# A change to a kernel

A Trainium2 kernel in raw Bass. Each change is traced through the code before it is run; then its result is given, and at the end why.

## The inputs

From the reference program:

~~~python
kernel_name = 'mk_decoder_preln_d1_seqx_r8_d85b9a'
~~~

The reference program's inputs, by name, type and shape:

~~~text
x: float32 [16, 56, 128]
ctx_1024: float32 [16, 1500, 128]
fside_BxS2_0: float32 [16, 1500]
L0_attn_qkv_w: float32 [384, 128]
L0_attn_qkv_b: float32 [384]
L0_attn_proj_w: float32 [128, 128]
L0_attn_proj_b: float32 [128]
L0_xattn_Wq: float32 [128, 128]
L0_xattn_Wk: float32 [128, 128]
L0_xattn_Wv: float32 [128, 128]
L0_xattn_Wo: float32 [128, 128]
L0_ffn_Wg: float32 [128, 32]
L0_ffn_W1: float32 [32, 128, 64]
L0_ffn_W2: float32 [32, 64, 128]
L0_ffn_W3: float32 [32, 128, 64]
L0_ffn_Ws1: float32 [128, 128]
L0_ffn_Ws2: float32 [128, 128]
L0_ffn_Ws3: float32 [128, 128]
~~~

## The kernel

This version passes the check below. Parts that the changes do not touch are left out, as marked.

~~~python
from contextlib import ExitStack
import numpy as np
import concourse.bass as bass
from concourse import mybir
from concourse.alu_op_type import AluOpType as ALU
F32 = mybir.dt.float32
F16 = mybir.dt.float16
U32 = mybir.dt.uint32
ACT = mybir.ActivationFunctionType
AX = mybir.AxisListType
B, S, D, H = 16, 56, 128, 16
HD = D // H
NKEY, KT = 1500, 12
KP = NKEY // KT
T = B * S
TT = T // 128
G = 4
HG = H // G
ROWS = 98
BIG = 32768.0
TWO_BIGS = float(np.array([BIG, BIG], np.float16).view(np.float32)[0])
SQ = float(HD) ** 0.5
SCALE = 1.0 / SQ
VW = H * (HD + 1)
NE, TOPK, HE = 32, 4, 64
CAP = 4 * T * TOPK // NE
# ... lines 27 to 31 left out
HALF = T // 2
NFIRST, NREST = 4, 4 * (G - 1)
PARTS = [((0, 4), (4, B)), ((0, 4), (4, B // 2), (B // 2, B))]
SELF_ROWS = 97
# ... lines 36 to 38 left out
MISC = ["T0", "K0", "T1", "K1", "T2", "K2", "sel", "V0", "V1", "V2", "mt", "tr"]
OFFSET = {"T": 2, "K": 2, "V": 2, "s": -1, "t": -1, "m": 1}
BEFORE_LOOP = 2 * B + 1
def live(r, c):
    return not isinstance(r, int) or 0 <= 3 * r + c < B
def prep_live(r, c):
    return not isinstance(r, int) or EARLY <= 3 * r + c < B
def used(r, c, use):
    return (prep_live if use[0] in "TKV" else live)(r, c + OFFSET[use[0]])
def misc_index(r, c, use):
    if not isinstance(r, int) and c < 1:
        return misc_index(r, c + 3, use) - 3 * len(MISC)
    i = 3 * r + c if isinstance(r, int) else c
    n = BEFORE_LOOP + sum(used(0, j, u) for j in range(-2, i) for u in MISC)
    n += [u for u in MISC if used(0, i, u)].index(use)
    return n if isinstance(r, int) else n + 3 * len(MISC) * r
def batch_index(r, c, use):
    return misc_index(r, c - 2, use)
def early(r, c):
    return isinstance(r, int) and 3 * r + c < EARLY
def self_uses(j):
    return [u for u, lag in (("tr", 3), ("sel", 2)) if 0 <= j - lag < B] + ["out"] * (j == OUT_STEP)
def self_index(r, c, use):
    j = 2 * r + c if isinstance(r, int) else c
    n = sum(len(self_uses(k)) for k in range(j)) + self_uses(j).index(use)
    return n if isinstance(r, int) else n + 2 * 2 * r
def self_live(r, c):
    return not isinstance(r, int) or 0 <= 2 * r + c < B
def chunks(s):
    return [(1, 6 + 2 * s + j) if s < 9 else (2, 2 * (s - 9) + j) for j in range(2)]
def build(nc, x_d, ctx_d, bias_d, qkv_w, qkv_b, proj_w, proj_b, wq, wk, wv, wo,
          wg, w1, w2, w3, ws1, ws2, ws3, out_d):
    with ExitStack() as stack:
        sb = lambda n, s, d: stack.enter_context(nc.sbuf_tensor(n, s, d))
        sem = lambda n: stack.enter_context(nc.semaphore(n))
        ident = sb("ident", [128, 128], F32)
        identh = sb("identh", [128, 128], F16)
        grp = sb("grp", [128, G, HG], F32)
# ... lines 77 to 79 left out
        zero = sb("zero", [128, 1, 1], F32)
        ones_h = sb("ones_h", [128, 128], F16)
        before = sb("before", [128, 128], F16)
        pairsel = sb("pairsel", [64, NP, 2, HE], F16)
        expert_no = sb("expert_no", [128, NE], F32)
        wnat = sb("wnat", [128, 8, 128], F32)
# ... lines 86 to 93 stand in the diff
        xn = sb("xn", [128, TT, D], F32)
        stats = sb("stats", [128, TT, 6], F32)
        mv = sb("mv", [128, TT, 2], F32)
        veps = sb("veps", [128, TT], F32)
        rstd = sb("rstd", [128, TT], F32)
        xt1 = sb("xt1", [128, T], F16)
        xt2 = sb("xt2", [128, T], F16)
        q1 = sb("q1", [128, T], F16)
        q2 = sb("q2", [128, T], F16)
        attn = sb("attn", [128, T], F32)
        qs = sb("qs", [SELF_ROWS, B, H, S], F16)
        late = sb("late", [128, 2, T], F32)
        qd = [late[:].rearrange("p a t -> p (a t)").bitcast(F16).rearrange("p (b h q) -> p b h q", b=B, h=HG),
              sb("qd2", [128, B, HG, S], F16)[:]]
        xt32, yt = late[:, 0], late[:, 1]
        qsb = [sb(f"qsb{n}", [128, H, S], F16) for n in range(3)]
        ks = [sb(f"ks{n}", [128, G, NKEY], F16) for n in range(3)]
        kself = ks[2][:, :, 0:T]
        ctx = [sb(f"ctx{n}", [128, KT, D], F32) for n in range(3)]
        ch = [sb(f"ch{n}", [128, 2, KT, D], F16) for n in range(3)]
        ct = sb("ct", [128, 2, KT, 128], F16)
        k12 = sb("k12", [128, 2, NKEY], F16)
        v = [sb(f"v{n}", [128, KT, VW], F32) for n in range(3)]
        bcol = sb("bcol", [KP, B, KT], F32)
        bh = sb("bh", [KP, B, KT], F16)
        bh32 = sb("bh32", [KP, B, KT], F32)
        bres = sb("bres", [KP, B, KT], F32)
        brow = sb("brow", [KT, B, KP], F16)
# ... lines 122 to 124 left out
        mrow = sb("mrow", [8, 112], F16)
        mself = sb("mself", [112, B, 8], F32)
        mrow_self = sb("mrow_self", [128, 112], F16)
# ... lines 128 to 132 left out
        wh = [flat(ks[1], F16, 512, 768 * NW + 512 * n).rearrange("p (a b) -> p a b", a=4) for n in range(NW)]
        act_sb = [flat(v[0], F32, HALF, HALF * n) for n in range(2)]
        mid_sb = [flat(v[1], F32, HALF, HALF * n) for n in range(2)]
        u_sb = [flat(v[2], F32, HALF, HALF * n) for n in range(2)]
# ... lines 137 to 147 left out
        chosen_h = flat(ks[2], F16, 224).rearrange("p (j e) -> p j e", e=NE)
        gpair = flat(ks[2], F16, 448, 256).rearrange("p (j e) -> p j e", e=64)
        gt = flat(ks[2], F16, T, 1024)[0:64]
        ps = stack.enter_context(nc.psum_tensor("ps", [128, 8, 512], F32))
# ... lines 152 to 162 left out
        b_loaded = sem("b_loaded")
# ... lines 164 to 166 left out
        wt1_ok = sem("wt1_ok")
        wt2_ok = sem("wt2_ok")
        ln_step = sem("ln_step")
        rstd_ok = sem("rstd_ok")
        xn_ok = sem("xn_ok")
        xt_psum = sem("xt_psum")
# ... lines 173 to 181 stand in the diff
        qs_ok = [sem(f"qs_ok{n}") for n in range(3)]
# ... lines 183 to 189 stand in the diff
        mselfr_ok = sem("mselfr_ok")
        mself_row = sem("mself_row")
        st_done = sem("st_done")
        exp_done = sem("exp_done")
        pv_done = sem("pv_done")
        o_read = sem("o_read")
        prep_psum = sem("prep_psum")
        prep_read = {u: sem(f"prep_read{u}") for u in "TKV"}
# ... lines 198 to 238 left out
        X = ((0, 512), (512, T))
        SELF_W, CROSS_W = 0, 4
        def split_matmul(out, a1, a2, b1, b2):
            nc.tensor.matmul(out, a1, b1, start=True, stop=False)
            nc.tensor.matmul(out, a1, b2, start=False, stop=False)
            return nc.tensor.matmul(out, a2, b1, start=False, stop=True)
# ... lines 245 to 248 left out
        def use_read(r, c, use):
            if early(r, c):
                return prep_read[use[0]], 3 * (3 * r + c) + int(use[1]) + 1
# ... lines 252 to 256 left out
        def _(sp):
# ... lines 258 to 263 left out
            for n in range(2):
                sp.dma_start(bq[:, n:n + 1], qb[n]).then_inc(b_loaded, 16)
            row = lambda a: a.rearrange("(o n) -> o n", o=1)
            sp.dma_start(bv[:], row(qkv_b[256:384]).to_broadcast([S, D])).then_inc(b_loaded, 16)
            sp.dma_start(bp[:], row(proj_b).to_broadcast([128, D])).then_inc(b_loaded, 16)
            sp.dma_start(wg_sb[:], wg).then_inc(b_loaded, 16)
            sp.dma_start(bcol[:], bias_d.rearrange("b (p t) -> p b t", t=KT)).then_inc(bias_loaded, 16)
            def load_ctx(r, c):
                if not live(r, c):
                    return
                if not isinstance(r, int) or 3 * r + c >= 3:
                    sp.wait_ge(ch_ok, 3 * r + c - 2)
                else:
                    sp.wait_ge(ctx_clear, 1)
                sp.dma_start(ctx[c % 3][0:KP], ctx_d[3 * r + c].rearrange("(p t) d -> p t d", t=KT)
                             ).then_inc(ctx_loaded[c % 3], 16)
            for c in range(3):
                load_ctx(0, c)
            def query_stacks(n, k):
                a, z = PARTS[n][k]
                sp.wait_ge(qd_ok[k], 5 * n + 5 if k < 2 else 5)
                for g in range(G):
                    for row0, part in ((0, 0), (32, 0), (64, 1)):
                        sp.dma_start(qs[row0:row0 + 32, a:z, HG * g:HG * g + HG, :],
                                     qd[part][32 * g:32 * g + 32, a:z]).then_inc(qs_ok[k], 16)
            def key_stacks(r, c):
                n, b = c % 3, 3 * r + c
                for g in range(G):
                    sp.dma_start(ks[n][96:97, g, :].rearrange("o (t k) -> o t k", t=KT),
                                 brow[:, bass.ds(b, 1), :]).then_inc((rest_ok if g else first_ok)[n], 16)
                sp.wait_ge(*use_read(r, c, "K2"))
                for g in range(G):
# ... lines 296 to 344 stand in the diff
            for c in (1, 2, 3, 4):
                iteration(4, c)
            def load_experts(n, a, b_, c_):
                for k, w in enumerate((a, b_, c_)):
                    dst = wf[n][:, k, :]
                    sp.dma_start(dst.rearrange("p (e h) -> p e h", e=2) if k < 2 and len(w.shape) == 3 else dst, w
                                 ).then_inc(we_loaded[n], 16)
            sp.wait_ge(st_done, B + KT * (B - 2))
# ... lines 353 to 356 left out
            def load_pair(u, n):
                if not isinstance(u, int) or u >= NW:
# ... lines 359 to 373 left out
        def _(pool):
# ... lines 375 to 383 left out
            step(memset(ident[:], 0.0))
            step(select(out=ident[:], in_=ident[:], compare_op=ALU.not_equal, fill=1.0, base=0,
                        pattern=[[-1, 128]], channel_multiplier=1))
            nc.gpsimd.tensor_copy(identh[:], ident[:]).then_inc(ident_ok, 1)
            step(select(out=grp[:], in_=grp[:], compare_op=ALU.is_ge, fill=0.0, base=0,
                        pattern=[[-32, G], [-HD, HG]], channel_multiplier=1))
            select(out=grp[:], in_=grp[:], compare_op=ALU.is_ge, fill=0.0, base=HD - 1,
                   pattern=[[32, G], [HD, HG]], channel_multiplier=-1).then_inc(grp_ok, 1)
# ... lines 392 to 396 left out
            def rstd_of(n, half):
                pool.wait_ge(ln_step, 3 * (2 * n + half) + 3)
                tiles = slice(*((0, 4), (4, TT))[half])
                nc.gpsimd.tensor_tensor(rstd[:, tiles], veps[:, tiles], mhalf[:, tiles], ALU.pow
                                        ).then_inc(rstd_ok, 1)
            def split_ctx(r, c):
                if not live(r, c):
# ... lines 404 to 406 left out
                if not isinstance(r, int) or b >= 3:
                    if isinstance(r, int):
# ... lines 409 to 411 left out
                nc.gpsimd.tensor_tensor(ch[n][:, 0], ctx[n][:], zero[:].to_broadcast([128, KT, D]), ALU.add
                                        ).then_inc(ch_step, 1)
                pool.wait_ge(ch_step, b + 1)
                nc.gpsimd.tensor_tensor(ch[n][:, 1], ctx[n][:], ch[n][:, 0], ALU.subtract).then_inc(ch_ok, 1)
# ... lines 416 to 458 left out
            def split_experts(u, n, it):
# ... lines 460 to 465 left out
                nc.gpsimd.tensor_tensor(wh[n][:, 2:4], wf[n][:, 0:2], wh[n][:, 0:2], ALU.subtract
# ... lines 467 to 476 left out
        def _(pe):
            mm, tr = nc.tensor.matmul, nc.tensor.transpose
            pe.wait_ge(ident_ok, 1)
            pe.wait_ge(w_loaded, 6 * 16)
            for half in range(2):
                for n in range(4):
                    last = tr(ps[:, half, 128 * n:128 * n + 128], wnat[:, 4 * half + n], ident[:])
                last.then_inc(wt_psum, 1)
            def transpose_norm(n, half, bank):
                a, z = X[half]
                pe.wait_ge(xn_ok, TT * n + z // 128)
                for j in range(a // 128, z // 128):
                    last = tr(ps[:, bank, 128 * j - a:128 * j - a + 128], xn[:, j], ident[:])
                last.then_inc(xt_psum, 1)
            def project(weight, half, bank, done):
                cols = slice(HALF * half, HALF * half + HALF)
                split_matmul(ps[:, bank, 0:HALF], wt1[:, weight], wt2[:, weight],
                             xt1[:, cols], xt2[:, cols]).then_inc(done, 1)
            def out_project(n, half, out, done):
                a, z = X[half]
                for j in range(a // 128, z // 128):
                    last = mm(out[:, 128 * j - a:128 * j - a + 128], attn[:, 128 * j:128 * j + 128],
                              wt32[:, n], start=True, stop=True)
                last.then_inc(done, 1)
            def ctx_transpose(r, c, j):
                if not early(r, c):
                    pe.wait_ge(misc_read, batch_index(r, c, f"T{j}"))
# ... lines 504 to 506 left out
                bank = use_bank(r, c, j).bitcast(F16)
                for part in range(2):
                    for t in range(4):
                        o = 512 * part + 128 * t
                        last = tr(bank[:, o:o + 128], ch[c % 3][:, part, 4 * j + t], identh[:])
                last.then_inc(use_filled(r, c, "T0")[0], 1)
            def key_project(r, c, j):
                if early(r, c):
                    pe.wait_ge(*use_read(r, c, f"T{j}"))
# ... lines 516 to 519 left out
                split_matmul(out, wt1[:, CROSS_W + 1], wt2[:, CROSS_W + 1], c1, c2
                             ).then_inc(use_filled(r, c, "K0")[0], 1)
            def value_project(r, c, j):
# ... lines 523 to 526 left out
                for t in range(4):
                    last = split_matmul(use_bank(r, c, j)[0:KP, 128 * t:128 * t + 128],
                                        ct[:, 0, 4 * j + t, 0:KP], ct[:, 1, 4 * j + t, 0:KP],
                                        wt1[:, CROSS_W + 2], wt2[:, CROSS_W + 2])
                last.then_inc(use_filled(r, c, "V0")[0], 1)
            prepare = {"T": ctx_transpose, "K": key_project, "V": value_project}
            for half in range(2):
                transpose_norm(0, half, 2 + half)
# ... lines 535 to 543 stand in the diff
                    if not (isinstance(r, int) and r == 0):
                        pe.wait_ge(mself_ok, b - 3)
                    for pair in range(8):
                        last = mm(ps[0:112, k, S * pair:S * pair + S],
                                  qs[0:96, bass.ds(b, 1), 2 * pair:2 * pair + 2, :].rearrange("p o h q -> p (o h q)"),
# ... lines 549 to 557 stand in the diff
            last.then_inc(bt_psum, 1)
# ... lines 559 to 565 stand in the diff
                prepare[use[0]](0, 1, int(use[1]))
# ... lines 567 to 576 stand in the diff
                for quad in range(4):
                    mm(obank[32 * quad:32 * quad + 27, 0:168], vt[0:keys, 27 * quad:27 * quad + 27],
                       pt[0:keys, 168 * quad:168 * quad + 168], start=first, stop=last_, skip_group_check=True)
                for quad in range(4):
                    done = mm(obank[32 * quad:32 * quad + 9, 168:224], vt[0:keys, 108 + 9 * quad:117 + 9 * quad],
                              pt[0:keys, 672 + S * quad:672 + S * quad + S], start=False, stop=last_,
                              skip_group_check=True)
                done.then_inc(pv_done, 1)
            def pick_heads():
                for k in range(4):
                    last = mm(misc[0:S, 36 * k:36 * k + 36], osb[:, S * k:S * k + S],
                              pick[:, k % 3].rearrange("p a b -> p (a b)"), start=True, stop=True)
                last.then_inc(misc_done, 1)
            def self_step(r, c):
                j, k = 2 * r + c, c % 2
                if self_live(r, c):
                    tokens = bass.ds(S * j, S)
                    if not (isinstance(r, int) and j < 2):
                        pe.wait_ge(exp_done, j - 1)
                    for g in range(G):
                        last = mm(sbank[k][0:S, g // 2, 224 * (g % 2):224 * (g % 2) + 224],
                                  kself[0:SELF_ROWS, g, tokens],
                                  qs[0:SELF_ROWS, bass.ds(j, 1), HG * g:HG * g + HG, :].rearrange("p o h q -> p (o h q)"),
                                  start=True, stop=True)
                    last.then_inc(st_done, 1)
                    if not (isinstance(r, int) and j < 2):
                        pe.wait_ge(vself_ok, j - 1)
                    mm(mbank[k][0:S, 0:D], xt1[:, tokens], wt1[:, SELF_W + 2], start=True, stop=False)
                    mm(mbank[k][0:S, 0:D], xt1[:, tokens], wt2[:, SELF_W + 2], start=False, stop=False)
                    mm(mbank[k][0:S, 0:D], xt2[:, tokens], wt1[:, SELF_W + 2], start=False, stop=True
                       ).then_inc(vself_psum, 1)
                if self_live(r, c - 3):
                    pe.wait_ge(misc_read, self_index(r, c, "tr"))
                    tr(misc[:, 0:128], tok[:], ident[:]).then_inc(misc_done, 1)
                if self_live(r, c - 1):
                    pe.wait_ge(vself_ok, j)
                    pe.wait_ge(exp_done, j)
                    if not (isinstance(r, int) and j < 2):
# ... lines 615 to 620 left out
                if isinstance(r, int) and j == OUT_STEP:
                    pe.wait_ge(misc_read, self_index(r, c, "out"))
                    out_project(0, 0, misc, misc_done)
                if isinstance(r, int) and j == OUT_STEP + 3:
                    pe.wait_ge(vself_ok, B)
                    transpose_norm(1, 0, 4)
                if isinstance(r, int) and j == OUT_STEP + 4:
                    pe.wait_ge(xt2_ok, 3)
                    project(CROSS_W, 0, 5, q_psum)
# ... lines 630 to 648 left out
            pe.wait_ge(prep_read["V"], 9)
            def max_chunk(r, c, off, k):
                b, n = 3 * r + c + off, (c + off) % 3
                pair, part = k // 3, k % 3
                if k == 0:
                    pe.wait_ge(qsb_ok[n], 16 * (r + (c + off) // 3 + 1))
# ... lines 655 to 659 left out
                mm(mbank[k % 2][0:112, 0:CH], qsb[n][0:ROWS - 1, 2 * pair:2 * pair + 2].rearrange("p h q -> p (h q)"),
                   ks[n][0:ROWS - 1, pair // 2, CH * part:CH * part + CH], start=True, stop=True).then_inc(mx_psum, 1)
            def pv_tile(r, c, t):
                tile = B + KT * (3 * r + c) + t
                pe.wait_ge(exp_done, tile + 1)
                if t == 0:
# ... lines 666 to 669 left out
                    pe.wait_ge(o_read, B + 3 * r + c)
                times_v(v[c % 3][:, t], p[t % 2], KP, t == 0, t == KT - 1)
            def iteration(r, c):
                for s in range(KT):
                    use = MISC[s]
                    if used(r, c, use):
                        if use[0] in "TKV":
                            prepare[use[0]](r, c + 2, int(use[1]))
                        else:
                            pe.wait_ge(misc_read, misc_index(r, c, use))
                        if use == "sel":
                            pe.wait_ge(o_read, B + 3 * r + c)
                            pick_heads()
                        elif use == "tr":
                            tr(misc[:, 0:128], tok[:], ident[:]).then_inc(misc_done, 1)
                        elif use == "mt":
                            pe.wait_ge(mcol_ok, 3 * r + c + 2)
                            tr(misc[0:8, 0:112], mcol[:], ident[0:112, 0:112]).then_inc(misc_done, 1)
                    if live(r, c):
                        if s == 0:
                            pe.wait_ge(mrow_in[c % 3], 16 * (r + c // 3 + 1))
                        pe.wait_ge(exp_done, B + KT * (3 * r + c) + s - 1)
                        for g in range(G):
                            last = mm(sbank[s % 2][0:KP, g // 2, 224 * (g % 2):224 * (g % 2) + 224],
                                      ks[c % 3][0:ROWS, g, KP * s:KP * s + KP],
                                      qsb[c % 3][0:ROWS, HG * g:HG * g + HG].rearrange("p h q -> p (h q)"),
                                      start=True, stop=True)
                        last.then_inc(st_done, 1)
                    if s == 0 and live(r, c - 1):
                        pv_tile(r, c - 1, KT - 1)
                    if s > 0 and live(r, c):
                        pv_tile(r, c, s - 1)
                    for off, k in chunks(s):
                        if live(r, c + off):
                            max_chunk(r, c, off, k)
# ... lines 705 to 711 left out
            pe.wait_ge(misc_read, misc_index(4, 4, "tr") + 1)
# ... lines 713 to 717 left out
            for j in range(TT):
                last = mm(ps[:, 7, NE * j:NE * j + NE], xt32[:, 128 * j:128 * j + 128], wg_sb[:],
                          start=True, stop=True)
            last.then_inc(lg_psum, 1)
            hb = [[ps[:, 3 * n + k, 0:HALF] for k in range(3)] for n in range(2)]
            yb = [ps[:, 6, 0:HALF], ps[:, 7, 0:HALF]]
            def hidden(u, n, half, pr):
                step = 2 * u + half
                cols = slice(HALF * half, HALF * half + HALF)
                if not (isinstance(u, int) and u == 0):
# ... lines 728 to 730 left out
                for k in range(2):
                    last = split_matmul(hb[half][k], wh[n][:, k], wh[n][:, 2 + k], xt1[:, cols], xt2[:, cols])
                if pr is not None:
                    last = mm(hb[half][2], pairsel[:, bass.ds(pr, 1)].rearrange("p o e h -> p (o e h)"),
                              gt[:, cols], start=True, stop=True)
                last.then_inc(h_psum, 1)
            def down(u, n, half, first=False, final=False):
                pe.wait_ge(u_ok, 2 * u + half + 1)
                mm(yb[half], wf[n][:, 2], u_sb[half], start=first, stop=final,
# ... lines 740 to 744 left out
            for j in range(TT):
                for k in range(j):
                    mm(ps[:, 2, NE * j:NE * j + NE], ones_h[:], chosen_h[:, k], start=(k == 0), stop=False)
                last = mm(ps[:, 2, NE * j:NE * j + NE], before[:], chosen_h[:, j], start=(j == 0), stop=True)
# ... lines 749 to 752 left out
            for j in range(TT):
                last = tr(ps[0:64, 5, :].bitcast(F16)[:, 128 * j:128 * j + 128], gpair[:, j], identh[:])
# ... lines 755 to 771 left out
            for half, (a, z) in enumerate(X):
                pe.wait_ge(yt_ok, 2)
                for j in range(a // 128, z // 128):
                    last = tr(ps[:, half, 128 * j - a:128 * j - a + 128], yt[:, 128 * j:128 * j + 128], ident[:])
                last.then_inc(yt_psum, 1)
        @block.scalar
        def _(act):
            A = nc.scalar.activation
# ... lines 780 to 785 stand in the diff
                a, z = X[half]
                act.wait_ge(xt_psum, 2 * n + half + 1)
                if n == 2:
                    A(xt32[:, a:z], ps[:, bank, 0:z - a], ACT.Copy)
                A(xt1[:, a:z], ps[:, bank, 0:z - a], ACT.Copy).then_inc(xt1_ok, 1)
            def second_queries(n, k):
                a, z = PARTS[n][k]
                act.wait_ge(q2_ok, 2 * n + (2 if n == 0 or k == 2 else 1))
                if n:
                    for m in range(2):
                        act.wait_ge(qs_ok[m], 12 * 16)
                for h in range(HG):
                    A(qd[1][:, a:z, h, :], q2[:].rearrange("p (b q) -> p b q", b=B)[:, a:z], ACT.Copy,
                      scale=headmask[:, h:h + 1]).then_inc(qd_ok[k], 1)
            for half in range(2):
# ... lines 801 to 822 stand in the diff
            def take_values(r, c, j):
                act.wait_ge(*use_filled(r, c, f"V{j}"))
                A(v[c % 3][0:KP, 4 * j:4 * j + 4, :].rearrange("p t (h e) -> p t h e", h=H)[:, :, :, 0:HD],
                  use_bank(r, c, j)[0:KP, :].rearrange("p (t h e) -> p t h e", t=4, h=H), ACT.Copy
                  ).then_inc(use_read(r, c, "V0")[0], 1)
            take = {"K": take_keys, "V": take_values}
            for use in PREP[3:6]:
                take[use[0]](0, 0, int(use[1]))
            act.wait_ge(bt_psum, 1)
            for k, bank in enumerate((2, 3, 0, 7)):
                last = A(brow[:, 4 * k:4 * k + 4, :],
                         ps[0:KT, bank, :].rearrange("p (b k) -> p b k", b=4)[:, :, 0:KP], ACT.Copy)
            last.then_inc(brow_ok, 1)
# ... lines 836 to 845 stand in the diff
                    act.wait_ge(st_done, j + 1)
                    if not (isinstance(r, int) and j < 2):
                        act.wait_ge(pv_done, j - 1)
                    A(p[k][0:S].rearrange("p (a c) -> p a c", a=2), sbank[k][0:S, :, 0:448], ACT.Exp,
                      scale=SCALE).then_inc(exp_done, 1)
                if self_live(r, c - 3):
                    act.wait_ge(misc_done, self_index(r, c, "tr") + 1)
                    A(attn[:, bass.ds(S * (j - 3), S)], misc[:, 0:S], ACT.Copy).then_inc(misc_read, 1)
                if self_live(r, c - 1):
# ... lines 855 to 857 left out
                    A(osb[:], obank[:, 0:224], ACT.Copy).then_inc(o_read, 1)
                if isinstance(r, int) and j == OUT_STEP + 3:
                    norm_out(1, 0, 4)
                if isinstance(r, int) and j == OUT_STEP + 4:
                    act.wait_ge(q_psum, 3)
                    A(q1[:, 0:HALF], ps[:, 5, 0:HALF], ACT.Copy).then_inc(q1_ok, 1)
                if isinstance(r, int) and j == OUT_STEP + 5:
# ... lines 865 to 877 left out
            act.wait_ge(pv_done, B)
# ... lines 879 to 881 left out
            A(q1[:, HALF:T], ps[:, 3, 0:HALF], ACT.Copy).then_inc(q1_ok, 1)
            second_queries(1, 2)
            act.wait_ge(bias_step, 3)
            def iteration(r, c):
                i = 3 * r + c
                for s in range(KT):
                    use = MISC[s]
                    if used(r, c, use):
                        if use[0] in "KV":
                            take[use[0]](r, c + 2, int(use[1]))
                        elif use == "tr":
                            act.wait_ge(misc_done, misc_index(r, c, use) + 1)
                            A(attn[:, bass.ds(S * (i - 1), S)], misc[:, 0:S], ACT.Copy).then_inc(misc_read, 1)
                        elif use == "mt":
                            act.wait_ge(misc_done, misc_index(r, c, use) + 1)
                            A(mrow[:], misc[0:8, 0:112], ACT.Copy, scale=1.0 / BIG).then_inc(misc_read, 1)
                    if live(r, c):
                        tile = B + KT * i + s
                        act.wait_ge(st_done, tile + 1)
                        act.wait_ge(pv_done, tile - 1)
                        A(p[s % 2][0:KP].rearrange("p (a c) -> p a c", a=2), sbank[s % 2][0:KP, :, 0:448],
                          ACT.Exp, scale=SCALE,
                          bias=bres[:, bass.ds(i, 1), s:s + 1].rearrange("p o t -> p (o t)")).then_inc(exp_done, 1)
                    if s == 0 and live(r, c - 1):
                        act.wait_ge(pv_done, B + KT * i)
                        A(osb[:], obank[:, 0:224], ACT.Copy).then_inc(o_read, 1)
            for c in (-2, -1, 0):
                iteration(0, c)
            with act.Fori(0, 4, 1) as r:
                for c in (1, 2, 3):
                    iteration(r, c)
            for c in (1, 2, 3, 4):
                iteration(4, c)
# ... lines 915 to 917 left out
            A(prob, logit, ACT.Exp).then_inc(rt_exp, 1)
            def silu(u, half):
                step = 2 * u + half
                act.wait_ge(h_psum, step + 1)
                if not (isinstance(u, int) and u == 0):
                    act.wait_ge(u_ok, step - 1)
                A(act_sb[half], ps[:, 3 * half, 0:HALF], ACT.Silu).then_inc(silu_ok, 1)
# ... lines 925 to 929 left out
            for half in range(2):
                act.wait_ge(y_done, 2 * NP + 1 + half)
                A(yt[:, HALF * half:HALF * half + HALF], ps[:, 6 + half, 0:HALF], ACT.Copy).then_inc(yt_ok, 1)
        @block.vector
        def _(dve):
# ... lines 935 to 947 left out
            def norm_apply(n, half):
                dve.wait_ge(rstd_ok, 2 * n + half + 1)
                for j in range(*((0, 4), (4, TT))[half]):
                    V.tensor_scalar(xn[:, j], xs[:, j], mv[:, j, 0:1], rstd[:, j:j + 1],
                                    ALU.subtract, ALU.mult).then_inc(xn_ok, 1)
            def norm_out(n, half, bank):
                a, z = X[half]
                dve.wait_ge(xt1_ok, 2 * n + half + 1)
                V.tensor_tensor(xt2[:, a:z], ps[:, bank, 0:z - a], xt1[:, a:z], ALU.subtract).then_inc(xt2_ok, 1)
            def first_queries(n, k):
                a, z = PARTS[n][k]
                dve.wait_ge(q1_ok, 2 * n + (2 if n == 0 or k == 2 else 1))
                if n:
                    for m in range(2):
                        dve.wait_ge(qs_ok[m], 12 * 16)
                shape = [128, z - a, HG, S]
                V.tensor_tensor(qd[0][:, a:z],
                                q1[:].rearrange("p (b o q) -> p b o q", b=B, o=1)[:, a:z].to_broadcast(shape),
                                headmask[:].rearrange("p (a h b) -> p a h b", a=1, b=1).to_broadcast(shape),
                                ALU.mult).then_inc(qd_ok[k], 1)
            def add_to_x(half, bank, done):
                a, z = ((0, 4), (4, TT))[half]
                V.tensor_tensor(xs[:, a:z], xs[:, a:z],
                                bank[:, 0:128 * (z - a)].rearrange("p (j d) -> p j d", d=D), ALU.add
                                ).then_inc(done, 1)
            dve.wait_ge(x_loaded, 16)
            for half in range(2):
                norm_stats(0, half)
            for half in range(2):
                norm_apply(0, half)
            dve.wait_ge(grp_ok, 1)
# ... lines 979 to 984 stand in the diff
                norm_out(0, half, 2 + half)
            dve.wait_ge(bias_loaded, 16)
            V.tensor_scalar(bh[:], bcol[:], SQ / BIG, None, ALU.mult).then_inc(bias_step, 1)
            dve.wait_ge(bias_step, 1)
            V.tensor_copy(bh32[:], bh[:]).then_inc(bias_step, 1)
            dve.wait_ge(bias_step, 2)
            V.scalar_tensor_tensor(bres[:].rearrange("p b t -> p (b t)"), bh32[:].rearrange("p b t -> p (b t)"),
                                   -BIG / SQ, bcol[:].rearrange("p b t -> p (b t)"), ALU.mult, ALU.add
                                   ).then_inc(bias_step, 1)
# ... lines 994 to 1009 stand in the diff
                V.tensor_copy(ct[:, :, 4 * j:4 * j + 4, :],
                              use_bank(r, c, j).bitcast(F16).rearrange("p (a t k) -> p a t k", a=2, t=4)
                              ).then_inc(use_read(r, c, "T0")[0], 1)
            def take_keys(r, c, j):
                dve.wait_ge(k1_ok, 3 * (3 * r + c) + j + 1)
                V.tensor_tensor(k12[:, 1, CH * j:CH * j + CH], use_bank(r, c, j)[:, 0:CH],
                                k12[:, 0, CH * j:CH * j + CH], ALU.subtract).then_inc(use_read(r, c, "K0")[0], 1)
            take = {"T": take_ctx, "K": take_keys}
            def self_maxima(r):
                for k in range(4):
                    b = 4 * r + k
                    dve.wait_ge(mself_psum, b + 1)
                    V.tensor_reduce(mself[:, bass.ds(b, 1), :].rearrange("p o k -> p (o k)"),
                                    ps[0:112, k, 0:8 * S].rearrange("p (k s) -> p k s", k=8),
                                    axis=AX.X, op=ALU.max, negate=True).then_inc(mself_ok, 1)
# ... lines 1025 to 1032 left out
            with dve.Fori(1, B // 4, 1) as r:
# ... lines 1034 to 1036 left out
            V.tensor_tensor(xs[:], xs[:], bp[:].rearrange("p (o d) -> p o d", o=1).to_broadcast([128, TT, D]),
                            ALU.add).then_inc(xb_ok, 1)
            def normalize(batches):
                part = misc[0:S, 0:144].rearrange("p (k a e) -> p k a e", k=4, a=4)
                V.reciprocal(rec[:], part[:, :, :, HD]).then_inc(norm_step, 1)
                dve.wait_ge(norm_step, batches + 1)
                V.tensor_tensor(tok[0:S, 0:96].rearrange("p (a k e) -> p k a e", a=4, k=3), part[:, 0:3, :, 0:HD],
                                rec[:, 0:3, :].rearrange("p k (a o) -> p k a o", o=1).to_broadcast([S, 3, 4, HD]),
                                ALU.mult)
                V.tensor_tensor(tok[0:S, 96:128].rearrange("p (a e) -> p a e", a=4), part[:, 3, :, 0:HD],
                                rec[:, 3, :].rearrange("p (a o) -> p a o", o=1).to_broadcast([S, 4, HD]),
                                ALU.mult).then_inc(misc_read, 1)
            def self_step(r, c):
                j, k = 2 * r + c, c % 2
                if self_live(r, c):
                    dve.wait_ge(vself_psum, j + 1)
                    if not (isinstance(r, int) and j < 2):
                        dve.wait_ge(pv_done, j - 1)
                    V.tensor_tensor(v[2][0:S, k].rearrange("p (h e) -> p h e", h=H)[:, :, 0:HD],
                                    mbank[k][0:S, 0:D].rearrange("p (h e) -> p h e", h=H),
                                    bv[:].rearrange("p (h e) -> p h e", h=H), ALU.add).then_inc(vself_ok, 1)
# ... lines 1058 to 1060 left out
                if isinstance(r, int) and j == OUT_STEP:
# ... lines 1062 to 1066 left out
                if isinstance(r, int) and j == OUT_STEP + 1:
                    norm_apply(1, 0)
                if isinstance(r, int) and j == OUT_STEP + 3:
                    norm_out(1, 0, 4)
                if isinstance(r, int) and j == OUT_STEP + 4:
                    dve.wait_ge(q1_ok, 3)
                    V.tensor_tensor(q2[:, 0:HALF], ps[:, 5, 0:HALF], q1[:, 0:HALF], ALU.subtract).then_inc(q2_ok, 1)
# ... lines 1074 to 1096 left out
            V.tensor_tensor(q2[:, HALF:T], ps[:, 3, 0:HALF], q1[:, HALF:T], ALU.subtract).then_inc(q2_ok, 1)
            first_queries(1, 2)
            def iteration(r, c):
                i = 3 * r + c
                for s in range(KT):
                    use = MISC[s]
                    if used(r, c, use):
                        if use[0] in "TK":
                            take[use[0]](r, c + 2, int(use[1]))
                        elif use == "sel":
                            dve.wait_ge(misc_done, misc_index(r, c, use) + 1)
                            normalize(B + i - 1)
                    for off, k in chunks(s):
                        if not live(r, c + off):
                            continue
                        b = i + off
                        dve.wait_ge(mx_psum, NCH * b + k + 1)
                        if k == 0 and not (isinstance(r, int) and b == 0):
                            dve.wait_ge(mcol_ok, b)
                        V.tensor_reduce(mx[:, k // 3, k % 3:k % 3 + 1], mbank[k % 2][0:112, 0:CH],
                                        axis=AX.X, op=ALU.max).then_inc(mx_read, 1)
                        if k == NCH - 1:
                            dve.wait_ge(mx_read, NCH * (b + 1))
                            V.tensor_reduce(mcol[:], mx[:], axis=AX.X, op=ALU.max, negate=True).then_inc(mcol_ok, 1)
# ... lines 1121 to 1163 left out
            def shared(half):
                dve.wait_ge(silu_ok, half + 1)
                V.tensor_tensor(u_sb[half], ps[:, 3 * half + 1, 0:HALF], act_sb[half], ALU.mult).then_inc(u_ok, 1)
# ... lines 1167 to 1174 left out
            V.tensor_copy(gt, ps[0:64, 5, :].bitcast(F16)[:, 0:T]).then_inc(gt_ok, 1)
            def gated(u, half):
                step = 2 * u + half
                dve.wait_ge(silu_ok, step + 1)
                V.tensor_tensor(mid_sb[half], ps[:, 3 * half + 1, 0:HALF], act_sb[half], ALU.mult).then_inc(mid_ok, 1)
                dve.wait_ge(mid_ok, step - 1)
                dve.wait_ge(y_done, step - 1)
                V.tensor_tensor(u_sb[half], ps[:, 3 * half + 2, 0:HALF], mid_sb[half], ALU.mult).then_inc(u_ok, 1)
# ... lines 1183 to 1203 left out
    (x, ctx, bias, qkv_w, qkv_b, proj_w, proj_b, wq, wk, wv, wo, wg, w1, w2, w3, ws1, ws2, ws3) = args
# ... lines 1205 to 1207 left out
~~~

## The check

Each version is built for the chip and then run in the instruction-level simulator with its race detector on. The run must end, and the outputs must be finite and agree with the reference within bounds. A version can fail by a data race, a semaphore race, a deadlock, NaN or inf, wrong values, a read of memory that it has not written, or a refusal by the build. The simulator fills memory that was never written with NaN and refuses most reads of bytes that still belong to an earlier tile.

## Change 1, to the kernel above

~~~diff
--- before.py
+++ after.py
@@ -86,8 +86,10 @@
         wt32 = sb("wt32", [128, 2, 128], F32)
         wt1 = sb("wt1", [128, 8, 128], F16)
         wt2 = sb("wt2", [128, 8, 128], F16)
+        wk3 = sb("wk3", [128, 2, G, 3, 32], F16)
         wg_sb = sb("wg_sb", [128, NE], F32)
         bq = sb("bq", [128, 2], F32)
+        bk = sb("bk", [96, G], F32)
         bv = sb("bv", [S, D], F32)
         bp = sb("bp", [128, D], F32)
         xs = sb("xs", [128, TT, D], F32)
@@ -173,9 +175,11 @@
         xt1_ok = sem("xt1_ok")
         xt2_ok = sem("xt2_ok")
         q_psum = sem("q_psum")
+        bk_psum = sem("bk_psum")
         k_psum = sem("k_psum")
         q1_ok = sem("q1_ok")
         q2_ok = sem("q2_ok")
+        bk_ok = sem("bk_ok")
         ks1_ok = sem("ks1_ok")
         ks2_ok = sem("ks2_ok")
         qd_ok = [sem(f"qd_ok{n}") for n in range(3)]
@@ -183,7 +187,6 @@
         qsb_ok = [sem(f"qsb_ok{n}") for n in range(3)]
         vself_psum = sem("vself_psum")
         vself_ok = sem("vself_ok")
-        kself_ok = sem("kself_ok")
         mself_psum = sem("mself_psum")
         mself_ok = sem("mself_ok")
         mselft_psum = sem("mselft_psum")
@@ -296,49 +299,47 @@
                     for row0, part in ((0, 0), (32, 1), (64, 0)):
                         sp.dma_start(ks[n][row0:row0 + 32, g, :], k12[32 * g:32 * g + 32, part, :]
                                      ).then_inc((rest_ok if g else first_ok)[n], 16)
-            sp.wait_ge(ks2_ok, 2)
-            for g in range(G):
-                for row0, part in ((0, 0), (32, 1), (64, 0)):
-                    sp.dma_start(kself[row0:row0 + 32, g, :], k12[32 * g:32 * g + 32, part, 0:T]
-                                 ).then_inc(kself_ok, 16)
+            def load_queries(r, c):
+                n, b = c % 3, 3 * r + c
+                if isinstance(r, int) and b < 4:
+                    sp.wait_ge(qs_ok[0], 2 * 12 * 16)
+                else:
+                    sp.wait_ge(qs_ok[1], 2 * 12 * 16)
+                    sp.wait_ge(qs_ok[2], 12 * 16)
+                sp.dma_start(qsb[n][0:96], qs[0:96, bass.ds(b, 1)].rearrange("p o h q -> p (o h) q")
+                             ).then_inc(qsb_ok[n], 16)
             query_stacks(0, 0)
             query_stacks(0, 1)
             sp.wait_ge(brow_ok, 1)
             sp.wait_ge(big_ok, 1)
-            for c in range(2):
-                key_stacks(0, c)
+            key_stacks(0, 0)
+            load_ctx(0, 3)
             sp.wait_ge(mselfr_ok, 1)
             sp.dma_start(qs[96:97].rearrange("o b (k h) q -> o (b k) (h q)", k=8), mrow_self[:]
                          ).then_inc(mself_row, 16)
+            key_stacks(0, 1)
             sp.wait_ge(st_done, B // 2)
             query_stacks(1, 0)
+            load_queries(0, 0)
             query_stacks(1, 1)
+            load_queries(0, 1)
+            sp.wait_ge(st_done, B)
+            key_stacks(0, 2)
+            load_queries(0, 2)
+            query_stacks(1, 2)
             def iteration(r, c):
-                if prep_live(r, c + 3) and (not isinstance(r, int) or 3 * r + c >= 0):
+                if not isinstance(r, int) or 3 * r + c >= 1:
                     load_ctx(r, c + 3)
-                n, b = (c + 2) % 3, 3 * r + c + 2
-                if live(r, c + 2):
-                    if isinstance(r, int) and b < 4:
-                        sp.wait_ge(qs_ok[0], 2 * 12 * 16)
-                    else:
-                        sp.wait_ge(qs_ok[1], 2 * 12 * 16)
-                        sp.wait_ge(qs_ok[2], 12 * 16)
-                    if prep_live(r, c + 2):
-                        sp.wait_ge(st_done, B + KT * (b - 2))
-                    sp.dma_start(qsb[n][0:96], qs[0:96, bass.ds(b, 1)].rearrange("p o h q -> p (o h) q")
-                                 ).then_inc(qsb_ok[n], 16)
                 if prep_live(r, c + 2):
+                    sp.wait_ge(st_done, B + KT * (3 * r + c))
+                    load_queries(r, c + 2)
                     key_stacks(r, c + 2)
                 if live(r, c + 1):
                     sp.wait_ge(misc_read, misc_index(r, c, "mt") + 1)
                     sp.dma_start(qsb[(c + 1) % 3][97:98].rearrange("o (k h) q -> o k (h q)", k=8), mrow[:]
                                  ).then_inc(mrow_in[(c + 1) % 3], 16)
-            for c in (-2, -1):
+            for c in (-1, 0):
                 iteration(0, c)
-            sp.wait_ge(st_done, B)
-            key_stacks(0, 2)
-            query_stacks(1, 2)
-            iteration(0, 0)
             with sp.Fori(0, 4, 1) as r:
                 for c in (1, 2, 3):
                     iteration(r, c)
@@ -535,9 +536,22 @@
             pe.wait_ge(wt2_ok, 2)
             pe.wait_ge(xt2_ok, 2)
             for half in range(2):
-                project(SELF_W + 1, half, half, k_psum)
-            for half in range(2):
                 project(SELF_W, half, 4 + half, q_psum)
+            pe.wait_ge(b_loaded, 5 * 16)
+            for g in range(G):
+                for k in range(3):
+                    last = mm(ps[32 * k:32 * k + 32, 0, g:g + 1], ident[:, 32 * g:32 * g + 32], bq[:, 1:2],
+                              start=True, stop=True)
+            last.then_inc(bk_psum, 1)
+            for u in range(2 * G):
+                g, cols = u // 2, slice(HALF * (u % 2), HALF * (u % 2) + HALF)
+                if u == 3:
+                    pe.wait_ge(bk_ok, 1)
+                if u >= 4:
+                    pe.wait_ge(ks2_ok, u - 3)
+                k1w, k2w = (wk3[:, n, g].rearrange("p a c -> p (a c)") for n in range(2))
+                split_matmul(ps[0:96, (1, 6, 7, 0)[u % 4], 0:HALF], k1w, k2w, xt1[:, cols], xt2[:, cols]
+                             ).then_inc(k_psum, 1)
             def self_maxima(r):
                 for k in range(4):
                     b = 4 * r + k
@@ -549,9 +563,11 @@
                                   kself[0:96, pair // 2, bass.ds(S * b, S)], start=True, stop=True)
                     last.then_inc(mself_psum, 1)
             pe.wait_ge(q2_ok, 2)
+            pe.wait_ge(ks2_ok, 6)
             for use in PREP[0:6]:
                 prepare[use[0]](0, 0, int(use[1]))
             pe.wait_ge(bias_step, 2)
+            pe.wait_ge(ks2_ok, 8)
             for b in range(B):
                 last = tr(ps[0:KT, (2, 3, 0, 7)[b // 4], 128 * (b % 4):128 * (b % 4) + KP],
                           bh32[:, b], ident[0:KP, 0:KP])
@@ -559,7 +575,6 @@
             for use in PREP[6:]:
                 prepare[use[0]](0, 0, int(use[1]))
             pe.wait_ge(brow_ok, 1)
-            pe.wait_ge(kself_ok, 12 * 16)
             pe.wait_ge(qs_ok[0], 12 * 16)
             self_maxima(0)
             for use in PREP[0:3]:
@@ -567,10 +582,10 @@
             pe.wait_ge(qs_ok[1], 12 * 16)
             with pe.Fori(1, B // 4, 1) as r:
                 self_maxima(r)
+            pe.wait_ge(mself_ok, B)
+            tr(ps[:, 0, 0:112], mself[:].rearrange("p b k -> p (b k)"), ident[0:112, 0:112]).then_inc(mselft_psum, 1)
             for use in PREP[3:]:
                 prepare[use[0]](0, 1, int(use[1]))
-            pe.wait_ge(mself_ok, B)
-            tr(ps[:, 0, 0:112], mself[:].rearrange("p b k -> p (b k)"), ident[0:112, 0:112]).then_inc(mselft_psum, 1)
             pe.wait_ge(mselfr_ok, 1)
             pe.wait_ge(mself_row, 16)
             def times_v(vt, pt, keys, first, last_):
@@ -780,6 +795,9 @@
             for half in range(2):
                 act.wait_ge(wt_psum, half + 1)
                 src = ps[:, half, :].rearrange("p (n e) -> p n e", n=4)
+                if half == 0:
+                    A(wk3[:, 0], src[:, SELF_W + 1].rearrange("p (g a c) -> p g a c", g=G, a=1).to_broadcast([128, G, 3, 32]),
+                      ACT.Copy)
                 A(wt32[:, half], src[:, 3], ACT.Copy)
                 A(wt1[:, 4 * half:4 * half + 4], src, ACT.Copy).then_inc(wt1_ok, 1)
             def norm_out(n, half, bank):
@@ -801,22 +819,24 @@
                 norm_out(0, half, 2 + half)
             act.wait_ge(b_loaded, 5 * 16)
             for half in range(2):
-                act.wait_ge(k_psum, half + 1)
-                A(k12[:, 0, HALF * half:HALF * half + HALF], ps[:, half, 0:HALF], ACT.Identity,
-                  bias=bq[:, 1:2]).then_inc(ks1_ok, 1)
-            for half in range(2):
                 act.wait_ge(q_psum, half + 1)
                 A(q1[:, HALF * half:HALF * half + HALF], ps[:, 4 + half, 0:HALF], ACT.Identity,
                   bias=bq[:, 0:1]).then_inc(q1_ok, 1)
             act.wait_ge(mask_ok, 1)
             second_queries(0, 0)
+            act.wait_ge(bk_psum, 1)
+            A(bk[:], ps[0:96, 0, 0:G], ACT.Copy).then_inc(bk_ok, 1)
+            act.wait_ge(bk_ok, 1)
+            for u in range(2 * G):
+                g, cols = u // 2, slice(HALF * (u % 2), HALF * (u % 2) + HALF)
+                act.wait_ge(k_psum, u + 1)
+                A(kself[0:96, g, cols], ps[0:96, (1, 6, 7, 0)[u % 4], 0:HALF], ACT.Identity,
+                  bias=bk[:, g:g + 1]).then_inc(ks1_ok, 1)
             second_queries(0, 1)
             def take_keys(r, c, j):
                 act.wait_ge(*use_filled(r, c, f"K{j}"))
                 if j == 0:
-                    if isinstance(r, int) and 3 * r + c == 0:
-                        act.wait_ge(kself_ok, 12 * 16)
-                    else:
+                    if not isinstance(r, int) or 3 * r + c > 0:
                         act.wait_ge(first_ok[(c - 1) % 3], 16 * NFIRST * (r + (c - 1) // 3 + 1))
                         act.wait_ge(rest_ok[(c - 1) % 3], 16 * NREST * (r + (c - 1) // 3 + 1))
                 A(k12[:, 0, CH * j:CH * j + CH], use_bank(r, c, j)[:, 0:CH], ACT.Copy).then_inc(k1_ok, 1)
@@ -836,10 +856,10 @@
             act.wait_ge(ones_ok, 1)
             for use in PREP[6:]:
                 take[use[0]](0, 0, int(use[1]))
+            act.wait_ge(mselft_psum, 1)
+            A(mrow_self[:], ps[:, 0, 0:112], ACT.Copy, scale=1.0 / BIG).then_inc(mselfr_ok, 1)
             for use in PREP[3:]:
                 take[use[0]](0, 1, int(use[1]))
-            act.wait_ge(mselft_psum, 1)
-            A(mrow_self[:], ps[:, 0, 0:112], ACT.Copy, scale=1.0 / BIG).then_inc(mselfr_ok, 1)
             def self_step(r, c):
                 j, k = 2 * r + c, c % 2
                 if self_live(r, c):
@@ -979,6 +999,9 @@
             V.tensor_reduce(headmask[:], grp[:].rearrange("p g h -> p h g"), axis=AX.X, op=ALU.add).then_inc(mask_ok, 1)
             for half in range(2):
                 dve.wait_ge(wt1_ok, half + 1)
+                if half == 0:
+                    V.tensor_tensor(wk3[:, 1], ps[:, 0, 128:256].rearrange("p (g a c) -> p g a c", g=G, a=1)
+                                    .to_broadcast([128, G, 3, 32]), wk3[:, 0], ALU.subtract)
                 V.tensor_tensor(wt2[:, 4 * half:4 * half + 4], ps[:, half, :].rearrange("p (n e) -> p n e", n=4),
                                 wt1[:, 4 * half:4 * half + 4], ALU.subtract).then_inc(wt2_ok, 1)
             for half in range(2):
@@ -994,16 +1017,16 @@
             dve.wait_ge(b_loaded, 5 * 16)
             for half in range(2):
                 cols = slice(HALF * half, HALF * half + HALF)
-                dve.wait_ge(ks1_ok, half + 1)
-                V.scalar_tensor_tensor(k12[:, 1, cols], ps[:, half, 0:HALF], bq[:, 1:2], k12[:, 0, cols],
-                                       ALU.add, ALU.subtract).then_inc(ks2_ok, 1)
-            for half in range(2):
-                cols = slice(HALF * half, HALF * half + HALF)
                 dve.wait_ge(q1_ok, half + 1)
                 V.scalar_tensor_tensor(q2[:, cols], ps[:, 4 + half, 0:HALF], bq[:, 0:1], q1[:, cols],
                                        ALU.add, ALU.subtract).then_inc(q2_ok, 1)
             dve.wait_ge(mask_ok, 1)
             first_queries(0, 0)
+            for u in range(2 * G):
+                g, cols = u // 2, slice(HALF * (u % 2), HALF * (u % 2) + HALF)
+                dve.wait_ge(ks1_ok, u + 1)
+                V.scalar_tensor_tensor(kself[32:64, g, cols], ps[32:64, (1, 6, 7, 0)[u % 4], 0:HALF], bk[32:64, g:g + 1],
+                                       kself[32:64, g, cols], ALU.add, ALU.subtract).then_inc(ks2_ok, 1)
             first_queries(0, 1)
             def take_ctx(r, c, j):
                 dve.wait_ge(*use_filled(r, c, f"T{j}"))
~~~

### Trace

1. The hunks, in order.
- New tiles `wk3` [128,2,G,3,32] F16 and `bk` [96,G] F32.
- Semaphores `bk_psum` and `bk_ok` are added; `kself_ok` goes.
- SP: the `kself` DMAs go; `load_queries` is split out; key stacks, `load_ctx(0, 3)` and query loads are reordered; `iteration` starts at c=-1.
- PE: K projection becomes q first, a bias matmul into bank 0, then eight projections into banks (1,6,7,0).
- PE waits `ks2_ok` 6 and 8; the `kself_ok` wait goes; the `mself` transpose moves ahead of `PREP[3:]`.
- ACT: `wk3[:, 0]`, `bk` and `kself` hi writes; `take_keys` and `mrow_self` edits.
- DVE: `wk3[:, 1]` and the `kself` lo rows.

2. `wk3`. ACT fills `wk3[:, 0]` from bank 0, columns 128:256, before `A(wt1...).then_inc(wt1_ok, 1)` on its FIFO queue. DVE waits `wt1_ok` 1, then subtracts into `wk3[:, 1]`. It reads bank 0 while ACT is on bank 1. PE waits `wt2_ok` 2, which follows both. The patterns have three free dims, and DVE takes one PSUM input. Each [128,96] weight is three copies of group g. The first writers come before the first read, so this is closed.

3. `bk`. Twelve matmuls of `ident[:, 32g:32g+32]` with `bq[:, 1:2]` write `ps[32k:32k+32, 0, g:g+1]`, after `b_loaded` 80 (bq twice, bv, bp, wg). Does `start=True` destroy earlier columns? The Trainium skill's PSUM page says first_mm clears bits, not data, and nothing accumulates here, so the columns survive. Bank 0 was last read by the weight splits, covered by `wt2_ok` 2. ACT reads after `bk_psum`, and MATMULs complete in order. `bk_ok` then orders ACT's own use of `bk` as bias.

4. The eight projections.
- u=0,1,2 go to banks 1,6,7; u=3 goes to bank 0 behind `bk_ok` 1.
- u=4 reuses bank 1 behind `ks2_ok` 1; u=7 reuses bank 0 behind `ks2_ok` 4. Each wait names exactly the previous tenant's last reader.
- ACT at u writes `kself[0:96, g, cols]`. DVE waits `ks1_ok` u+1, reads the same bank after ACT, and overwrites rows 32:64.
- ACT's next bank differs from the one DVE reads, and PE comes back to it only after DVE, so no two engines share a bank.
- Rows become hi, lo, hi, as the removed DMAs produced. All DVE operands start in partition 32. A 448-column fp32 output fits one bank.

5. Do the three engines wait in a ring? DVE runs q2, `first_queries(0, 0)`, then the ks loop. ACT runs q1, `second_queries(0, 0)` (waits `q2_ok` 2), `bk`, then its loop. PE issues q, bk, then the loop. Each wait has its producer earlier in those orders, so there is no ring.

6. `kself` readers. PE dropped `kself_ok`, but `pe.wait_ge(ks2_ok, 8)` precedes the `bh32` transposes and so `self_maxima`. Row 96 was not written by the removed DMAs either; its writer is in left-out lines. `take_keys(0, 0)` lost its wait because self keys no longer pass through `k12`, so the first `k12` write has no earlier reader. Later batches keep `first_ok` and `rest_ok`.

7. Banks after the loop. `PREP[0:6]` starts at `ks2_ok` 6, which frees banks 1 and 6 but not 7 (u=6) or 0 (u=7). Could a prep use touch those? `use_bank` is left out. The old PE code wrote banks 0..3 in `self_maxima(0)` straight after `PREP[6:]` with no V wait, and bank 0 with the `mself` transpose after `PREP[3:]`, so bank 0 is evidently not a prep bank. Nothing printed settles bank 7 as firmly, though the `bh32` transposes write it between K and V without a K-read wait. The `bh32` transposes into 2, 3, 0, 7 wait for 8.

8. The moved transpose. `mself_ok` B says DVE has finished all bank 0 maxima. PE then transposes into bank 0, and `PREP[3:]` follows before `mselfr_ok`. By step 7 those uses avoid bank 0, so ACT's `mrow_self` copy is not overwritten. ACT's order moved in step. DVE cannot take K of batch 1 before its `Fori`: the old PE also issued those K uses after its own loop, which needs DVE's maxima. ACT's `take_keys(0, 1)` needs stacks of batch 0, which SP issues before waiting `mselfr_ok`. No cycle follows.

9. SP order.
- `key_stacks(0, 0)`, then `load_ctx(0, 3)` on `ch_ok` 1, meaning batch 0's split has read `ctx[0]`. It is the only issue of batch 3, since `iteration(0, 0)` fails `>= 1`. In the Fori, r=0 c=1 loads 4, and r=3 c=3 loads 15. For r=4, `live` stops it.
- `mself_row`, then `key_stacks(0, 1)`; ACT takes those keys after `mrow_self`.
- After `st_done` 8 come `query_stacks(1, 0)`, `load_queries(0, 0)` on `qs_ok[0]` 384, `query_stacks(1, 1)`, `load_queries(0, 1)`. No earlier reader of `qsb` 0 and 1 exists.
- `st_done` B precedes `key_stacks(0, 2)`, so `kself` is no longer read when `ks[2]` is overwritten.

10. Fori query loads. r=0, c=1 is batch 3: it waits `st_done` B+KT, so batch 0's score tiles are done, then `qs_ok[1]` 384 and `qs_ok[2]` 192. `qs_ok[0]` 384 was met on SP earlier. The last is r=4, c=1, batch 15, at `st_done` B+13·KT. Dropping c=-2 loses nothing: its `live(0, -1)` is false. Does postponing `mt` of batch 0 until after `key_stacks(0, 2)` and `query_stacks(1, 2)` hang? PE waits `prep_read["V"]` 9 before its iterations, and ACT and DVE run part 2 of the queries before theirs, so both stacks can be issued without `mrow`.

11. Space grows by 1536+16 bytes per partition. Listed tiles come near 200 KiB, with several lines left out, so a total cannot be formed.

12. Ranking: no certain fault was found. The riskiest access is the reuse of banks 7 and 0 by later work, closed by `pe.wait_ge(ks2_ok, 8)` for the printed users. The left-out `use_bank` and the space total remain open. The forecast is that the version passes.

Verdict before the run: it passes the check (chance of passing: 82 in 100).

### Result

The version failed with a data race.

~~~text
PsumBankConflict: PSUM bank conflict (core 0): PE WRITE(ps) and the earlier Activation READ(ps) both use PSUM bank 4, partitions 0-31, and nothing orders them: the earlier instruction is Activation instruction #42 and engine PE is only synchronized with Activation instructions through #40.
Prior Instruction I-4532 : ACT Activation wait:S[prep_psum]>=17 out=[dt.float32@v1_set+576:[[1728, 125], [9, 64], [1, 8]]] in=[dt.float32@ps_set+2048:[[4096, 125], [1, 512]], 0, 1, 0] func=ActivationFunctionType.Copy  update:S[prep_readV]++1
Current Instruction I-1358 :  PE Matmult out=[dt.float32@ps_set+2048:[[4096, 56], [1, 128]]] in=[dt.float16@wt1_set+256:[[1024, 128], [1, 128]], dt.float16@xt1_set:[[896, 128], [1, 56]]] start_tensor_calc=True stop_tensor_calc=False tile_size=(128, 64) tile_position=(0, 0) 
~~~

## Trying a fix

The PE line is `self_step(0, 0)`: `mm(mbank[k][0:S, 0:D], xt1[:, tokens], wt1[:, SELF_W + 2])` writes bank 4, [56, 128]. The Activation line is `take_values` reading bank 4 after `prep_psum` 17. With nine early uses per batch, use 17 is V1 of batch 1. PE issues it, but no wait before `self_step` covers ACT's read. Previously ACT ran the `mrow_self` copy after its `PREP[3:]` takes, so `mselfr_ok` 1 implied that the reads were done. The change moved that copy and its increment ahead of the takes, which removed this order. PE therefore needs a wait for all V reads of batches 0 and 1, 3 + 3 = 6 on `prep_read["V"]`. Placed beside the `mselfr_ok` wait, it also covers V2 and keeps the earlier maxima transpose.

~~~diff
--- before.py
+++ after.py
@@ -589,4 +589,5 @@
             pe.wait_ge(mselfr_ok, 1)
             pe.wait_ge(mself_row, 16)
+            pe.wait_ge(prep_read["V"], 6)
             def times_v(vt, pt, keys, first, last_):
                 for quad in range(4):
~~~

ACT's sixth V read precedes its self steps and needs nothing from PE beyond the already issued `PREP[3:]`, so the wait adds no ring. It restores the order that `mselfr_ok` gave over all earlier ACT reads. Later V increments belong to batch 2, whose products PE issues after this wait. No space is added. The remaining risk is a second fault in the reordered SP loads and stacks that this conflict hid. Chance of passing: 84 in 100.

The patched version passed the check.

The message and the pass together bear out that the V1 read of batch 1 needed an order before PE's self steps. The patched version was not run on a chip. The wait cures the fault and keeps the earlier `mself` transpose and `mrow_self` copy. It gives up overlap between the last V reads and the first self step. The named V1 read needs only a count of 5; 6 adds V2, whose bank is not printed.

## Why change 1 failed

An increment on an in-order engine certifies only the accesses ahead of it. Before the change, ACT's V reads of batch 1 were protected because `mselfr_ok` came after them. The Trainium skill's PSUM page says a TensorE write and a ScalarE read in one bank and quadrant at once raise `PSUM_COLLISION`, and that the colliding read mostly returns wrong data. The same would be expected on the chip whenever the two overlap (not run).

The trace in hindsight. Step 8 went wrong. It noted that `PREP[3:]` follows before `mselfr_ok` and said "ACT's order moved in step", but of the banks it asked only whether bank 0 would be overwritten, and beyond that only whether a cycle arose. It never asked what `pe.wait_ge(mselfr_ok, 1)` had guaranteed when the copy came last on ACT.

No printed PE wait of the failing version between `prepare[use[0]](0, 1, ...)` and `self_step` counts the V reads. The self steps write `sbank[k][0:S, g // 2, ...]`, `mbank[k]`, `misc` and `obank`. With two banks per `sbank`, that looks like all eight banks, so an unfinished value read had no evident safe bank.

Step 10 cites `prep_read["V"]` 9 for the main iterations, which is correct but too late for the self steps. Its reason for dropping c=-2 is incomplete: that trip also loaded batch 0's queries, now done by `load_queries(0, 0)`. Step 12 therefore ranked the wrong access: the riskiest was not the reuse of banks 7 and 0 but the self steps' reuse of the bank that batch 1's values were read from, and its forecast was false.

To carry over. When a signalling instruction moves earlier on an in-order engine, list every access that it moves ahead of and that its semaphore used to certify. For each one, check that another wait covers it before another engine reuses or reads the memory.
